# A change to a kernel

A Trainium2 kernel in raw Bass. Each change is traced through the code before it is run; then its result is given, and at the end why.

## The inputs

The reference program's inputs, by name, type and shape:

~~~text
x: float32 [6250, 128]
src: int32 [100000]
dst: int32 [100000]
edge_type_32: int32 [100000]
node_type_16: int32 [6250]
L0_gnn_Wk: float32 [2, 16, 128, 128]
L0_gnn_Wq: float32 [2, 16, 128, 128]
L0_gnn_Wv: float32 [2, 16, 128, 128]
L0_gnn_Wa: float32 [2, 16, 128, 128]
L0_gnn_Watt: float32 [2, 8, 32, 16, 16]
L0_gnn_Wmsg: float32 [2, 8, 32, 16, 16]
L0_gnn_pri: float32 [2, 8, 32]
L0_gnn_skip: float32 [2, 16]
L0_gnn_ln_g: float32 [2, 128]
L0_gnn_ln_b: float32 [2, 128]
L0_gnn_ff_w: float32 [128, 128]
L0_gnn_ff_b: float32 [128]
~~~

## The kernel

This version passes the check below. Parts that the changes do not touch are left out, as marked.

~~~python
import numpy as np
import concourse.bass as bass
from concourse import mybir
from contextlib import ExitStack
P = 128
N, E, D, H, HS, RT, NT, L = 6250, 100000, 128, 8, 16, 32, 16, 2
NTILES = -(-N // P)
NPAD = NTILES * P
SORTED_TILES = NTILES - 1 + NT
GROUP = 4
GROUPS = SORTED_TILES // GROUP
ETILES = -(-E // P)
# ... lines 13 to 37 left out
READY, TILE, READ, WEIGH = range(STEP_WORDS)
# ... lines 39 to 49 left out
PARTS = len(X_PART)
Z_BANK, OUT_BANK = (1, 7), (3, 4)
IN_BANK, QKV_BANK, SPREAD_BANK, TABLE_BANK, TABLE_BANKS = 0, 1, (2, 3), 4, 4
KV_RING = 4
# ... lines 54 to 71 left out
def gnn_kernel(nc, x, src, dst, etype, ntype, Wk, Wq, Wv, Wa, Watt, Wmsg, pri, skip, ln_g, ln_b, ff_w, ff_b, out):
# ... lines 73 to 76 left out
    with ctx:
        def sb(name, shape, dt):
            return ctx.enter_context(nc.sbuf_tensor(name, shape, dt))
        def sem(name):
            return ctx.enter_context(nc.semaphore(name))
# ... lines 82 to 97 left out
        w_parts = dram("relation_weight_parts", [L, 2, 3, H, HS, RT * HS], BF16)
# ... lines 99 to 139 left out
        w_rel = spare[:, 0:4096].bitcast(BF16).rearrange("p (k n) -> p k n", k=2 * H)
        x_spread = spare[:, 4096:6144].bitcast(BF16).rearrange("p (r k w d) -> p r k w d", r=2, k=2 * H, w=PARTS)
        kv_left = spare[:, 6144:6144 + 4 * D].rearrange("p (r k d) -> p r k d", r=2, d=HS)
        arena = sb("arena", [P, 6656], F32)
        zero_words = one_less_alpha[:, :]
        rel_f = [region_a[:, 13050:13050 + 1024], arena[:, 0:1024]]
        rel_p = [[whole[:, at:at + 512].bitcast(BF16) for whole, at in places]
                 for places in (((region_a, 9900), (region_a, 10412), (region_a, 10924)), ((arena, 1024), (arena, 3072), (arena, 3584)))]
        hot_lo = arena[:, 0:NTILES * P // 2].bitcast(BF16).rearrange("p (c e) -> p c e", c=NTILES)
        hot_hi = arena[:, 3136:3136 + NTILES * SORTED_TILES].bitcast(BF16).rearrange("p (c k i) -> p c k i", c=NTILES, k=2)
        tile_is_type = arena[:, 4 * GROUP * D:4 * GROUP * D + SORTED_TILES * NT].rearrange("p (i t) -> p i t", t=NT)
        def take(whole, base, words, pattern, **sizes):
            return whole[:, base:base + words].rearrange(pattern, **sizes), base + words
        group_of = dict(pattern="p (a b) -> p a b", a=GROUP)
        pairs = dict(pattern="p (r a b) -> p r a b", r=2, a=GROUP)
        g_inT, o = take(arena, 0, GROUP * D, **group_of)
        g_th, o = take(arena, o, GROUP * D, **group_of)
        g_h, o = take(arena, o, GROUP * D, **group_of)
# ... lines 158 to 164 stand in the diff
        ring = lambda n, words: dict(pattern="p (r a b) -> p r a b", r=n, a=GROUP, b=words)
        o_in, o = take(region, 0, RING * GROUP * SUMC, **ring(RING, SUMC))
        o_res, o = take(region, o, RING * GROUP * D, **ring(RING, D))
        o_x, o = take(region, o, RING * GROUP * D, **ring(RING, D))
        o_inT, o = take(region, o, 2 * GROUP * D, **ring(2, D))
        o_th, o = take(region, o, 2 * GROUP * D, **ring(2, D))
        o_h, o = take(region, o, 3 * GROUP * D, **ring(3, D))
        o_hn, o = take(region, o, 2 * GROUP * D, **ring(2, D))
        o_hnT, o = take(region, o, 2 * GROUP * D, **ring(2, D))
        o_y, o = take(region, o, 3 * GROUP * D, **ring(3, D))
        o_out, o = take(region, o, 2 * GROUP * D, **ring(2, D))
        hn_shift, o = take(region, o, 2 * GROUP, "p (r t) -> p r t", r=2)
        junk2 = sb("junk2", [1, 1], F32)
        bn_in = sb("bn_in", [P, 2, GROUP, 6], F32)
        mean_var = sb("mean_var", [P, 2, GROUP, 2], F32)
        var_eps = sb("var_eps", [P, 2, 2, GROUP], F32)
        rstd = sb("rstd", [P, 2, 2, GROUP], F32)
        out_mean_var = sb("out_mean_var", [P, 2, GROUP, 2], F32)
        out_shift = sb("out_shift", [P, 2, GROUP], F32)
        onehots, o = take(arena, 0, ONEHOT_RING * QUAD * P, "p (r s e) -> p r s e", r=ONEHOT_RING, s=QUAD)
        score, o = take(arena, o, 2 * BLOCK * H, "p (r s h) -> p r s h", r=2, h=H)
        masked, o = take(arena, o, BLOCK * H, "p (i j h) -> p i j h", i=PER_CHUNK, h=H)
        first_seg, o = take(arena, o, CLEN, "p e -> p e")
        last_seg, o = take(arena, o, CLEN, "p e -> p e")
        bwd, o = take(arena, o, CLEN, "p e -> p e")
        edge_max, o = take(arena, o, CLEN, "p e -> p e")
        below_max, o = take(arena, o, BLOCK * H, "p (s h) -> p s h", h=H)
        places_words = arena[:, o:o + DST_RING * QUAD * P // 2]
        edge_places = places_words.bitcast(BF16).rearrange("p (r e) -> p r e", r=DST_RING)
        flags, o = take(arena, o + DST_RING * QUAD * P // 2, 4 * CLEN, "p (r k e) -> p r k e", r=2, k=2)
        row_words, o = take(arena, o, 2 * CHUNKS * H, "p n -> p n")
        carry_words, o = take(arena, o, 2 * H * (CHUNKS + 1), "p (n h j) -> p n h j", n=2, h=H)
# ... lines 197 to 205 left out
        bank = [ctx.enter_context(nc.psum_tensor(f"bank{i}", [P, 512], F32)) for i in range(8)]
# ... lines 207 to 216 left out
        slot_rows_ready, slot_rows_in = sem("slot_rows_ready"), sem("slot_rows_in")
        slot_calc, slot_T, slot_copied, flags_stored = sem("slot_calc"), sem("slot_T"), sem("slot_copied"), sem("flags_stored")
        prep_done, nodes_ready, types_known = sem("prep_done"), sem("nodes_ready"), sem("types_known")
        layer_const_in, alpha_exp, layer_const_ready = sem("layer_const_in"), sem("alpha_exp"), sem("layer_const_ready")
        weights_in = sem("weights_in")
        rel_in, rel_scaled, rel_cast, rel_left = sem("rel_in"), sem("rel_scaled"), sem("rel_cast"), sem("rel_left")
        parts_stored, w_rel_in = [sem(f"parts_stored{w}") for w in range(3)], sem("w_rel_in")
        pad_rows_stored = sem("pad_rows_stored")
        gathered = [sem(f"gathered{i}") for i in range(2)]
        res_in = [sem(f"res_in{i}") for i in range(2)]
        stored = [sem(f"stored{i}") for i in range(2)]
        agg_in = [sem(f"agg_in{i}") for i in range(2)]
        rows_loaded = [sem(f"rows_loaded{i}") for i in range(RING)]
        agg_zeroed = sem("agg_zeroed")
        in_ready, hn_shifted, y_ready = sem("in_ready"), sem("hn_shifted"), sem("y_ready")
        scattered = [sem(f"scattered{i}") for i in range(2)]
        inT_psum, inT_ready, z_psum, tanh_done = sem("inT_psum"), sem("inT_ready"), sem("z_psum"), sem("tanh_done")
# ... lines 234 to 240 stand in the diff
        q_in = [sem(f"q_in{i}") for i in range(4)]
        table_psum, stage_act, stage_dve = sem("table_psum"), sem("stage_act"), sem("stage_dve")
        table_stored = [sem(f"table_stored{i}") for i in range(STAGES)]
        rows_in = [sem(f"rows_in{r}") for r in range(ROW_RING)]
        rows_ready = sem("rows_ready")
        onehot_ready, onehotT_ready = sem("onehot_ready"), sem("onehotT_ready")
        places_stored = sem("places_stored")
        places_in = [sem(f"places_in{i}") for i in range(DST_RING)]
        q_psum, prod_ready, score_ready = sem("q_psum"), sem("prod_ready"), sem("score_ready")
        flags_in = [sem(f"flags_in{i}") for i in range(2)]
        masked_ready, masked_T, scans_ready, fwd_ended = sem("masked_ready"), sem("masked_T"), sem("scans_ready"), sem("fwd_ended")
        chunk_rows, carry_ready, carry_T, max_ready, max_T = (sem("chunk_rows"), sem("carry_ready"), sem("carry_T"),
                                                              sem("max_ready"), sem("max_T"))
        below_ready, exp_ready, lower_ready, rescale_psum = (sem("below_ready"), sem("exp_ready"), sem("lower_ready"),
                                                             sem("rescale_psum"))
        lower_exp, exp_kept = sem("lower_exp"), sem("exp_kept")
        cross_ready = sem("cross_ready")
# ... lines 258 to 348 left out
        def shifted(i, par, n):
            return i + (par + n) // 2, (par + n) % 2
        def is_pair(i):
            return not isinstance(i, int) or 0 <= i < GROUPS // 2
        class Block:
            def __init__(self, turn, at):
                self.turn, self.at, self.b = turn, at, TURN * turn + at
                self.par, self.half = at % 2, (TURN // 2) * turn + at // 2
                self.known = isinstance(turn, int)
                self.real = not self.known or 0 <= self.b < NBLOCKS
            def shift(self, n):
                return Block(self.turn, self.at + n)
            def quad(self, l, q):
                return self.b * QPB + (l * NQUADS + q)
        def ahead(block_, q, n):
            return (block_, q + n) if q + n < QPB else (block_.shift(1), q + n - QPB)
# ... lines 365 to 370 left out
        def late_quad(block_, q, first):
            return (block_.shift(-1), q - first) if q >= first else (block_.shift(-2), q - first + QPB)
        def wait(eng, semaphore, value):
            if not (isinstance(value, int) and value <= 0):
                eng.wait_ge(semaphore, value)
# ... lines 376 to 378 left out
            def step(self, instruction):
                instruction.then_inc(self.semaphore, 1)
                self.n = self.n + 1
                return self.n
            def wait(self, upto=None):
                self.eng.wait_ge(self.semaphore, self.n if upto is None else upto)
        def repeat(eng, count, body, chain=None):
# ... lines 386 to 395 left out
        class Tile:
            def __init__(self, n):
                self.n, self.j, self.g = n, n % GROUP, n // GROUP
                self.k, self.par, self.gpar = n % KV_RING, n % 2, self.g % 2
                self.real = 0 <= n < SORTED_TILES
            def shift(self, n):
                return Tile(self.n + n)
# ... lines 403 to 414 left out
        TILES = SORTED_TILES
# ... lines 416 to 421 left out
        def _(sp):
# ... lines 423 to 455 left out
            for h in range(H):
                sp.dma_start(rel_pri[h * HS:(h + 1) * HS, 0, :], pri[0, h:h + 1, :].to_broadcast([HS, RT])).then_inc(rel_in, 16)
# ... lines 458 to 465 left out
            def load_relations(l):
                for k, w in enumerate((Watt, Wmsg)):
                    for h in range(H):
                        sp.dma_start(rel_f[l][h * HS:(h + 1) * HS, k * RT * HS:(k + 1) * RT * HS].rearrange("d (t o) -> d t o", o=HS),
                                     w[l, h].rearrange("t d o -> d t o")).then_inc(rel_in, 16)
                for h in range(H):
                    sp.dma_start(rel_pri[h * HS:(h + 1) * HS, l, :], pri[l, h:h + 1, :].to_broadcast([HS, RT])).then_inc(rel_in, 16)
            def store_parts(l):
                for w in range(3):
                    sp.wait_ge(rel_cast, 3 * l + w + 1)
                    for k in range(2):
                        sp.dma_start(w_parts[l, k, w].rearrange("h d n -> (h d) n"),
                                     rel_p[l][w][:, k * RT * HS:(k + 1) * RT * HS]).then_inc(parts_stored[w], 16)
            def relation_weights(l):
                for w in range(3):
                    sp.wait_ge(parts_stored[w], 32 * (l + 1))
                    for k, s in ((k, s) for s in range(PARTS) if W_PART[s] == w for k in range(2)):
                        sp.dma_start(w_rel[s * HS:(s + 1) * HS, k * H:(k + 1) * H, :],
# ... lines 484 to 527 left out
            def attend(l):
# ... lines 529 to 543 left out
                for k in range(KV_RING):
                    sp.wait_ge(q_scattered[k], 16 * (TILES // KV_RING) * (l + 1))
                if l == 0:
                    sp.wait_ge(pad_rows_stored, 16)
                sp.wait_ge(table_psum, 2 * H * TILES * (l + 1))
                for k, part in enumerate(Q_PARTS):
                    sp.dma_start(q_rows[:, part], q_dram.rearrange("(c p) d -> p c d", p=P)[:, part]).then_inc(q_in[k], 16)
                for par in range(2):
                    sp.wait_ge(stored[par], 16 * HALF_GROUPS * (l + 1))
# ... lines 553 to 574 left out
            for par in range(2):
                sp.wait_ge(scattered[par], 64 * HALF_GROUPS)
        @block.gpsimd
        def _(pool):
# ... lines 579 to 585 left out
            for c in range(SCOLS):
                pool.indirect_dma_start(out=srow[:, c].rearrange("p k e -> p (k e)"), out_offset=None, in_=edge_rows,
                                        in_offset=bass.IndirectOffsetOnAxis(ap=slot_et_i[:, c:c + 1], axis=0)).then_inc(slot_rows_in, 16)
            def left_of(l, n):
                pool.wait_ge(rel_cast, 3 * l + n + 1)
                nc.gpsimd.tensor_tensor(rel_f[l], rel_f[l], rel_p[l][n], ALU.subtract).then_inc(rel_left, 1)
            pool.wait_ge(nodes_ready, 1)
            def fused(l):
                def gather_piece(tile):
                    g, t = tile.g, tile.j
                    if t == 0:
                        wait(pool, hnT_psum, g - 1)
                        wait(pool, stored[g % 2], 16 * (g // 2))
                    pool.indirect_dma_start(out=g_hn[:, g % 2, t], out_offset=None, in_=x,
                                            in_offset=bass.IndirectOffsetOnAxis(ap=gather_node[:, tile.n:tile.n + 1], axis=0)
                                            ).then_inc(gathered[g % 2], 16)
                def gather_agg(g):
                    pool.wait_ge(node_sums_stored, NODES_DONE)
                    wait(pool, inT_psum, g - 1)
                    for t in range(GROUP):
                        n = g * GROUP + t
                        pool.indirect_dma_start(out=g_in[:, g % 2, t], out_offset=None, in_=agg_nodes,
                                                in_offset=bass.IndirectOffsetOnAxis(ap=gather_node[:, n:n + 1], axis=0)
                                                ).then_inc(agg_in[g % 2], 16)
                def power(g):
# ... lines 611 to 631 stand in the diff
                    pool.wait_ge(stage_dve, V * (l * TILES + tile.n + 1))
                    pool.indirect_dma_start(out=table.rearrange("(n t) d -> n (t d)", t=RT),
                                            out_offset=bass.IndirectOffsetOnAxis(ap=scatter_node[:, tile.n:tile.n + 1], axis=0),
                                            in_=stage[:, tile.n % STAGES].rearrange("p t n -> p (t n)"), in_offset=None,
                                            bounds_check=N - 1, oob_is_err=False).then_inc(table_stored[tile.n % STAGES], 16)
                for tile in STEPS + [Tile(SORTED_TILES)]:
                    if tile.shift(-1).real:
                        store_table(tile.shift(-1))
                    if l and tile.j == 3 and 0 <= tile.g + 2 < GROUPS:
                        power(tile.g + 2)
                    if tile.shift(2).real:
                        split_kv(tile.shift(2))
                        store_q(tile.shift(2))
                    if l == 0 and tile.n in REL_LEFT:
                        left_of(1, REL_LEFT.index(tile.n))
                    if l and tile.j == 1 and tile.group(3).real:
                        gather_agg(tile.g + 3)
                    coming = tile.shift(2 * GROUP + 2)
                    if l == 0 and coming.real:
                        gather_piece(coming)
            def finish():
# ... lines 653 to 662 left out
                def scatter(g):
                    pool.wait_ge(out_ready, g + 1)
                    for t in range(GROUP):
                        n = g * GROUP + t
                        pool.indirect_dma_start(out=out, out_offset=bass.IndirectOffsetOnAxis(ap=scatter_node[:, n:n + 1], axis=0),
                                                in_=o_out[:, g % 2, t], in_offset=None, bounds_check=N - 1, oob_is_err=False
# ... lines 669 to 674 left out
            def attend(l):
                for r in range(STAGES):
                    pool.wait_ge(table_stored[r], 16 * stage_uses(r) * (l + 1))
                def gather(quad):
# ... lines 679 to 683 left out
                    for s in range(QUAD):
# ... lines 685 to 687 left out
                        pool.indirect_dma_start(out=rows[:, r, s], out_offset=None, in_=table,
                                                in_offset=bass.IndirectOffsetOnAxis(ap=key_of[:, n:n + 1], axis=0)
# ... lines 690 to 694 left out
                def store_sums(c):
                    pool.indirect_dma_start(out=agg_dram, out_offset=bass.IndirectOffsetOnAxis(ap=place_row[:, c:c + 1], axis=0),
                                            in_=sums[:, c], in_offset=None,
# ... lines 698 to 719 left out
        def _(act):
            chain = Chain(act, act_chain)
            act.wait_ge(type_in, 32)
            for k, w in enumerate((Watt, Wmsg)):
                for h in range(H):
                    act.dma_start(rel_f[0][h * HS:(h + 1) * HS, k * RT * HS:(k + 1) * RT * HS].rearrange("d (t o) -> d t o", o=HS),
# ... lines 726 to 728 left out
            def cast_of(l, n):
# ... lines 730 to 733 left out
                nc.scalar.copy(rel_p[l][n], rel_f[l]).then_inc(rel_cast, 1)
# ... lines 735 to 747 left out
            def fused(l):
                if l:
                    layer_constants(0)
                def evict(tile, heads):
                    r, stored_ = stage_free(l, tile)
                    wait(act, table_stored[r], stored_)
                    for k in heads:
                        act.wait_ge(table_psum, 2 * H * (l * TILES + tile.n) + k + 1)
                        nc.scalar.copy(stage[:, r, :, k * HS:(k + 1) * HS],
                                       bank[TABLE_BANK + k % TABLE_BANKS][:, :].rearrange("p (t o) -> p t o", t=RT)).then_inc(stage_act, 1)
                def turn_hn(tile):
                    act.wait_ge(hnT_psum, l * GROUPS + tile.g + 1)
                    wait(act, qkv_psum, l * TILES + tile.n)
                    nc.scalar.copy(g_hnT, by_tile(bank[SPREAD_BANK[1]])).then_inc(hnT_ready, 1)
                def keep_qkv(tile):
                    act.wait_ge(qkv_psum, l * TILES + tile.n + 1)
                    for half in range(2):
# ... lines 765 to 773 stand in the diff
                    nc.scalar.copy(g_inT, by_tile(bank[IN_BANK])).then_inc(inT_ready, 1)
                def gate(tile):
                    act.wait_ge(z_psum, tile.g + 1)
                    wait(act, z_used, tile.g)
                    nc.scalar.activation(g_th, by_tile(bank[IN_BANK]), ACT.Tanh, scale=0.5).then_inc(tanh_done, 1)
                def step(tile):
                    if l == 0 and tile.n in PREP_GATES:
                        act.wait_ge(prep_done, PREP_GATES.index(tile.n) + 1)
                    coming = tile.group(2)
                    if tile.real:
                        evict(tile, ACT_HEADS[0:2])
                    if tile.j == 1 and tile.group(1).real:
                        turn_hn(tile.group(1))
                    if l and tile.j == 3 and tile.group(3).real and tile.n != -1:
                        turn_in(tile.group(3))
                    if l and tile.j == 0 and coming.real:
                        gate(coming)
                    if tile.real:
                        evict(tile, ACT_HEADS[2:4])
                    if tile.shift(2).real:
                        keep_qkv(tile.shift(2))
                    if l and tile.j in (1, 2) and coming.g >= 2 and coming.real:
                        scale_res(0, g_res, coming.g, coming.gpar, coming.g // 2, (2 * tile.j - 2, 2 * tile.j - 1))
                    if tile.real:
                        evict(tile, ACT_HEADS[4:6])
                    if l == 0 and tile.n in REL_CAST:
                        cast_of(1, REL_CAST.index(tile.n))
                    if tile.real:
                        evict(tile, ACT_HEADS[6:])
                    if l and tile.n == -1:
                        turn_in(tile.group(3))
# ... lines 805 to 810 left out
            def finish():
# ... lines 812 to 819 left out
                def turn_in(g):
                    act.wait_ge(inT_psum, GROUPS + g + 1)
                    wait(act, z_psum, GROUPS + g - 1 if g >= 2 else 0)
                    nc.scalar.copy(o_inT[:, g % 2], by_tile(bank[0])).then_inc(inT_ready, 1)
# ... lines 824 to 859 left out
            def attend(l):
# ... lines 861 to 872 left out
                def step(block_, q):
                    marked = late_quad(block_, q, FIRST_WEIGHED)
                    before = block_.shift(-1)
                    if q == FIRST_WEIGHED and before.real:
                        act.wait_ge(below_ready, before.b + (l * NBLOCKS + 1))
                        wait(act, weighted, before.quad(l, 0))
                        nc.scalar.activation(bank[EXP_BANK][:, 0:BLOCK * H].rearrange("p (s h) -> p s h", s=BLOCK), below_max[:, :, :],
                                             ACT.Exp).then_inc(exp_ready, 1)
                    if marked[0].real:
                        exponentials(*marked)
                    if q == FIRST_WEIGHED and before.real:
                        act.wait_ge(lower_ready, before.b + (l * NBLOCKS + 1))
                        nc.scalar.activation(lower[:, :], lower[:, :], ACT.Exp).then_inc(lower_exp, 1)
                    if marked[0].real:
                        mark(*marked)
# ... lines 888 to 890 left out
                for par in range(2):
                    act.wait_ge(stored[par], 16 * HALF_GROUPS * (l + 1))
# ... lines 893 to 912 left out
        def _(pe):
# ... lines 914 to 955 left out
            def fused(l):
# ... lines 957 to 959 left out
                def build(tile, heads):
                    for k in heads:
                        if k % H == 0:
                            pe.wait_ge(spreadT_ready[k // H], l * TILES + tile.n + 1)
                        used = l * TILES + tile.n if k >= TABLE_BANKS else l * TILES + tile.n - 1
# ... lines 965 to 968 left out
                def turn_hn(tile, before):
                    if l:
                        pe.wait_ge(hn_ready, tile.g + 1)
                    else:
                        pe.wait_ge(gathered[tile.gpar], 64 * (tile.g // 2) + 64)
                    wait(pe, spreadT_ready[1], l * TILES + before.n + 1)
                    for t in range(GROUP):
                        ins = nc.tensor.transpose(bank[SPREAD_BANK[1]][:, t * P:(t + 1) * P], g_hn[:, tile.gpar, t], ident[:, :])
                    ins.then_inc(hnT_psum, 1)
                def turn_spread(tile, half):
                    pe.wait_ge(spread_ready, l * TILES + tile.n + 1)
                    wait(pe, spreadT_ready[half], l * TILES + tile.n)
                    if half == 1 and tile.j == 2 and tile.group(1).real:
                        pe.wait_ge(hnT_ready, l * GROUPS + tile.g + 2)
                    for k in range(H):
                        ins = nc.tensor.transpose(bank[SPREAD_BANK[half]][:, :].bitcast(BF16)[:, k * P:(k + 1) * P],
                                                  x_spread[:, tile.par, half * H + k].rearrange("p w d -> p (w d)"), identb[:, :])
                    ins.then_inc(spread_T[half], 1)
# ... lines 987 to 993 stand in the diff
                    pe.wait_ge(in_ready, tile.g + 1)
                    wait(pe, z_used, tile.g)
                    for t in range(GROUP):
                        ins = nc.tensor.transpose(bank[IN_BANK][:, t * P:(t + 1) * P], g_in[:, tile.gpar, t, H:SUMC], ident[:, :])
                    ins.then_inc(inT_psum, 1)
                def project_in(tile, types):
                    pe.wait_ge(inT_ready, tile.g + 1)
                    for t in range(GROUP):
                        ins = nc.tensor.matmul(bank[IN_BANK][:, t * D:(t + 1) * D], g_inT[:, t],
                                               w_a[:, bass.ds(types[t], 1), :].rearrange("p a n -> p (a n)"), start=True, stop=True)
                    ins.then_inc(z_psum, 1)
                def step(tile):
                    if tile.n == 0:
                        pe.wait_ge(w_rel_in, 16 * 2 * PARTS * (l + 1))
                    new, spread, coming = tile.shift(3), tile.shift(1), tile.group(2)
                    new_types = tile_types(new.n, 1) if new.real else None
                    in_types = tile_types(coming.n, GROUP) if l and tile.j == 0 and coming.real else None
                    if tile.real:
                        build(tile, range(0, 4))
                    if tile.j == 1 and tile.group(1).real:
                        turn_hn(tile.group(1), tile)
                    if l and tile.j == 3 and tile.group(3).real and tile.n != -1:
                        turn_in(tile.group(3))
                    if l and tile.j == 0 and coming.real:
                        project_in(coming, in_types)
                    if tile.real:
                        build(tile, range(4, 8))
                    if spread.real:
                        turn_spread(spread, 0)
                    if tile.real:
                        build(tile, range(8, 12))
                    if new.real:
                        project_qkv(new, new_types)
                    if tile.real:
                        build(tile, range(12, 16))
                    if spread.real:
                        turn_spread(spread, 1)
                    if l and tile.n == -1:
                        turn_in(tile.group(3))
                    if l == 0 and 0 <= tile.n - SLOT_TILE < SCOLS:
                        turn_slots(tile.n - SLOT_TILE)
                    if l == 0 and 0 <= tile.n - SLOT_TILE - SCOLS < 2:
                        turn_columns(tile.n - SLOT_TILE - SCOLS)
# ... lines 1037 to 1081 left out
            def attend(l):
# ... lines 1083 to 1107 left out
                def step(block_, q):
                    before = block_.shift(-1)
                    turn_no = before.b + (l * NBLOCKS + 1)
                    if before.real and q == FIRST_SUMMED:
                        pe.wait_ge(cross_ready, turn_no)
                        nc.tensor.matmul(bank[CHAIN_BANK][:, 0:H], cross_hot[:, :], lower[:, :], start=True, stop=True).then_inc(rescale_psum, 1)
                    late = late_quad(block_, q, FIRST_SUMMED)
                    if late[0].real:
                        sum_quad(*late)
                    if block_.real:
                        coming = ahead(block_, q, Q_AHEAD)
                        if coming[0].real:
                            fetch_q(*coming, slot_tile(block_.b, q + Q_AHEAD))
                    if not before.real:
                        return
                    if q == 0:
                        pe.wait_ge(masked_ready, turn_no)
                        for n in range(PER_CHUNK):
                            ins = nc.tensor.transpose(bank[CHAIN_BANK][:, n * P:(n + 1) * P],
                                                      masked[:, n].rearrange("p j h -> p (j h)"), ident[:, :])
                        ins.then_inc(masked_T, 1)
                    if q == 1:
                        pe.wait_ge(fwd_ended, turn_no)
                        pe.wait_ge(scans_ready, turn_no)
                        by_head = ident[:, :].rearrange("p (j h) -> p h j", h=H)
                        for n, column in enumerate((fwd_end[:, :], first_seg[:, CLEN - 1:CLEN], bwd[:, 0:1], last_seg[:, 0:1])):
                            ins = nc.tensor.matmul(bank[CHAIN_BANK][0:1, n * P:(n + 1) * P].rearrange("o (h j) -> o h j", h=H),
                                                   column, by_head, start=True, stop=True)
                        ins.then_inc(chunk_rows, 1)
                    if q == 2:
                        pe.wait_ge(carry_ready, turn_no)
                        for n in range(2):
                            ins = nc.tensor.matmul(bank[CHAIN_BANK][:, n:n + 1], carry_rows[0:1, n].rearrange("o j h -> o (j h)"),
                                                   ones[0:1, 0:1], start=True, stop=True)
                        ins.then_inc(carry_T, 1)
                    if q == 3:
                        pe.wait_ge(max_ready, turn_no)
                        for n in range(PER_CHUNK):
                            ins = nc.tensor.transpose(bank[CHAIN_BANK][:, n * P:(n + 1) * P], edge_max[:, n * P:(n + 1) * P], ident[:, :])
                        ins.then_inc(max_T, 1)
# ... lines 1148 to 1152 left out
                pe.wait_ge(stage_act, A * TILES * (l + 1))
                pe.wait_ge(stage_dve, V * TILES * (l + 1))
# ... lines 1155 to 1170 left out
        def _(dve):
# ... lines 1172 to 1176 left out
            def scale_relations(l):
                dve.wait_ge(rel_in, 16 * 3 * H * (l + 1))
                link(v.tensor_scalar(rel_pri[:, l], rel_pri[:, l], HS ** -0.5, None, ALU.mult))
                att = rel_f[l][:, 0:RT * HS].rearrange("p (t o) -> p t o", o=HS)
                v.tensor_tensor(att, att, bc(rel_pri[:, l], 2, HS), ALU.mult).then_inc(rel_scaled, 1)
# ... lines 1182 to 1239 left out
            chain.step(v.tensor_tensor(last_of, last_of, full_end, ALU.subtract))
            link(v.tensor_tensor(first_tile, first_tile, tiles_t, ALU.subtract))
# ... lines 1242 to 1295 left out
            def left_of_first(n):
                dve.wait_ge(rel_cast, n + 1)
                v.tensor_tensor(rel_f[0], rel_f[0], rel_p[0][n], ALU.subtract).then_inc(rel_left, 1)
# ... lines 1299 to 1315 left out
            link(v.scalar_tensor_tensor(later_at, tile_of_node, float(SPAN), turn_of, ALU.mult, ALU.subtract))
# ... lines 1317 to 1322 left out
            link(v.tensor_tensor(later_at, later_at, span_no, ALU.subtract))
# ... lines 1324 to 1327 left out
            link(v.scalar_tensor_tensor(slot_quad, slot_no, 1.0 / QUAD, slot_dt, ALU.mult, ALU.subtract))
# ... lines 1329 to 1334 left out
            link(v.tensor_tensor(bounds, starts, iota_free[:, 0:NTILES - 1], ALU.subtract))
            link(v.tensor_tensor(quad_cmp, bc(slot_no[:, 0:2], 2, NTILES - 1), bc(bounds, 1, 2), ALU.subtract))
# ... lines 1337 to 1340 left out
            link(v.tensor_tensor(s_loc, srow[:, :, 0, :], bc(slot_base, 2, P), ALU.subtract))
# ... lines 1342 to 1384 left out
            def divide(messages, total):
                link(v.tensor_scalar(total, total, 1e-30, None, ALU.max))
                link(v.reciprocal(total, total))
                v.tensor_tensor(messages, messages, bc(total, 3, HS), ALU.mult).then_inc(in_ready, 1)
            def statistics(par, kind, tiles, mean_var_, ready):
                for t in range(GROUP):
                    chain.step(v.bn_stats(bn_in[:, par, t, :], tiles(t)))
                chain.wait()
                dve.sem_inc(passed, 1)
                for t in range(GROUP):
                    chain.step(v.bn_aggr(mean_var_[:, par, t, :], bn_in[:, par, t, :]))
                chain.wait()
                v.tensor_scalar(var_eps[:, par, kind], mean_var_[:, par, :, 1], EPS, None, ALU.add).then_inc(ready, 1)
            def fused(l):
                if l:
                    layer_constants(0)
                def evict(tile, heads):
                    r, stored_ = stage_free(l, tile)
                    wait(dve, table_stored[r], stored_)
                    for k in heads:
                        dve.wait_ge(table_psum, 2 * H * (l * TILES + tile.n) + k + 1)
                        v.tensor_copy(stage[:, r, :, k * HS:(k + 1) * HS],
                                      bank[TABLE_BANK + k % TABLE_BANKS][:, :].rearrange("p (t o) -> p t o", t=RT)).then_inc(stage_dve, 1)
                def turn_spread(tile, half):
                    dve.wait_ge(spread_T[half], l * TILES + tile.n + 1)
# ... lines 1410 to 1415 stand in the diff
                def open_gate(tile):
                    z = bank[IN_BANK][:, :].rearrange("p (t d) -> p t d", t=GROUP)
                    wait(dve, hn_ready, tile.g)
                    dve.wait_ge(tanh_done, tile.g + 1)
                    v.scalar_tensor_tensor(g_h, g_th, 1.0, z, ALU.add, ALU.mult).then_inc(z_used, 1)
                def add_res(tile, half):
                    par, g, hh, res = tile.gpar, tile.g, g_h, g_res[:, tile.gpar]
                    dve.wait_ge(z_used, g + 1)
                    dve.wait_ge(res_scaled, 2 * g + (half + 1))
                    for t in (2 * half, 2 * half + 1):
                        chain.step(v.scalar_tensor_tensor(hh[:, t], hh[:, t], half_alpha[:, g * GROUP + t:g * GROUP + t + 1], res[:, t],
                                                          ALU.mult, ALU.add))
                    chain.wait()
                    for t in (2 * half, 2 * half + 1):
                        chain.step(v.bn_stats(bn_in[:, par, t, :], hh[:, t]))
                def variance(tile):
                    par = tile.gpar
                    chain.wait()
                    for t in range(GROUP):
                        chain.step(v.bn_aggr(mean_var[:, par, t, :], bn_in[:, par, t, :]))
                    chain.wait()
                    v.tensor_scalar(var_eps[:, par, 0], mean_var[:, par, :, 1], EPS, None, ALU.add).then_inc(var_ready, 1)
                def centre(tile):
                    par, hh = tile.gpar, g_h
                    dve.wait_ge(rstd_ready, tile.g + 1)
                    for t in range(GROUP):
                        chain.step(v.tensor_scalar(hh[:, t], hh[:, t], mean_var[:, par, t, 0:1], rstd[:, par, 0, t:t + 1],
                                                   ALU.subtract, ALU.mult))
# ... lines 1444 to 1451 left out
                def step(tile):
                    early, late = tile.group(1), tile.group(2)
                    if l == 0 and tile.n == PREP_GATES[1]:
                        dve.wait_ge(flags_stored, 32)
                        dve.wait_ge(places_stored, 16)
                        dve.wait_ge(pad_rows_stored, 16)
                        v.memset(junk2[:, :], 0.0).then_inc(prep_done, 1)
                    if tile.real:
                        turn_spread(tile, 1)
                        evict(tile, DVE_HEADS[0:2])
                    if l == 0 and tile.n == REL_SCALE:
                        scale_relations(1)
                    if l and tile.j == 0 and early.real:
                        scale(early)
                    if l and tile.j == 2 and late.real:
                        add_res(late, 0)
                    if l and tile.j == 3 and late.real:
                        variance(late)
                    if tile.real:
# ... lines 1471 to 1476 stand in the diff
                        offset(early)
                    if l and tile.j == 1 and late.real:
                        open_gate(late)
                    if l and tile.j == 2 and late.real:
                        add_res(late, 1)
                    if tile.real:
                        evict(tile, DVE_HEADS[6:])
                    if l and tile.j == 3 and late.real:
                        centre(late)
                    if l and tile.j == 2 and tile.group(3).real:
                        divide_in(tile.group(3))
                    if l == 0 and 0 <= tile.n - SLOT_TILE - 1 < SCOLS:
                        keep_slots(tile.n - SLOT_TILE - 1)
                    if l == 0 and 0 <= tile.n - SLOT_TILE - 1 - SCOLS < 2:
                        keep_columns(tile.n - SLOT_TILE - 1 - SCOLS)
                for tile in STEPS:
                    step(tile)
            def finish():
# ... lines 1495 to 1511 left out
                def shift(g):
                    dve.wait_ge(rstd_ready, GROUPS + g + 1)
                    wait(dve, hn_ready, GROUPS + g - 1 if g >= 2 else 0)
                    v.scalar_tensor_tensor(hn_shift[:, g % 2], mean_var[:, g % 2, :, 0], -1.0, rstd[:, g % 2, 0],
                                           ALU.mult, ALU.mult).then_inc(hn_shifted, 1)
# ... lines 1517 to 1530 left out
                for i in range(-4, GROUPS + 1):
                    if real(i + 1):
                        shift(i + 1)
# ... lines 1534 to 1541 left out
            def attend(l):
# ... lines 1543 to 1555 left out
                def head_sums(block_, q):
                    quad = block_.quad(l, q)
                    dve.wait_ge(prod_ready, quad + 1)
                    v.tensor_reduce(score[:, block_.par, q * QUAD:(q + 1) * QUAD, :],
                                    bank[Q_BANK[q_place(block_, q)]][:, :].rearrange("p (s h o) -> p s h o", s=QUAD, h=H),
                                    AX.X, ALU.add).then_inc(score_ready, 1)
                def weigh(block_, q, read):
# ... lines 1563 to 1566 left out
                    v.tensor_tensor(part[:, :, H:SUMC].rearrange("p s (h o) -> p s h o", h=H), msg,
                                    bc(bank[EXP_BANK][:, q * QUAD * H:(q + 1) * QUAD * H].rearrange("p (s h) -> p s h", s=QUAD), 3, HS),
# ... lines 1569 to 1584 left out
                def scale_crossing(b, tile):
# ... lines 1586 to 1591 left out
                    link(v.tensor_tensor(messages, messages, bc(rescale[:, :], 2, HS), ALU.mult))
                def find_maxima(block_, q, place):
                    b, old, half = block_.b + 1, block_.par, block_.half
# ... lines 1595 to 1643 left out
                    if (q, place) == (4, 0):
# ... lines 1645 to 1647 left out
                        v.tensor_tensor(by_half(below_max[:, :, :]), masked[:, :],
                                        bank[CHAIN_BANK][:, 0:CLEN].rearrange("p (i j h) -> p i j h", i=PER_CHUNK, h=H),
                                        ALU.subtract).then_inc(below_ready, 1)
                        chain.step(v.tensor_tensor(lower[:, :], carry_in[0:1, 0, 0, :, 0], bank[CHAIN_BANK][0:1, 0:H], ALU.subtract))
# ... lines 1652 to 1659 left out
                def step(block_, q):
                    late, weigh_next = late_quad(block_, q, FIRST_ADDED), late_quad(block_, q, FIRST_WEIGHED)
                    adding, weighing, before = late[0].real, weigh_next[0].real, block_.shift(-1)
                    if block_.real:
                        multiply(block_, q, rows_read(block_, q), step_words(block_, q, READ, 1, ROW_RING - 1)[0])
                    if adding:
                        tile = step_words(block_, q, TILE, 1, NTILES - 1)[0]
                    if adding and q == FIRST_ADDED:
                        scale_crossing(before.b, tile)
                    weigh_place = 0 if not block_.real and q != FIRST_WEIGHED else 3
                    for place in range(4):
                        if place == 0 and adding:
                            add(*late, tile)
                        if place == weigh_place and weighing:
                            weigh(*weigh_next, step_words(block_, q, WEIGH, 1, ROW_RING - 1)[0])
                        coming = ahead(block_, q, Q_AHEAD + 1)
                        if place == 0 and coming[0].real:
                            turned(*coming)
                        if place == 1 and block_.real:
                            head_sums(block_, q)
                        if before.real:
                            find_maxima(before, q, place)
# ... lines 1682 to 1685 left out
                dve.wait_ge(table_psum, 2 * H * TILES * (l + 1))
# ... lines 1687 to 1726 left out
~~~

## The check

Each version is built for the chip and then run in the instruction-level simulator with its race detector on. The run must end, and the outputs must be finite and agree with the reference within bounds. A version can fail by a data race, a semaphore race, a deadlock, NaN or inf, wrong values, a read of memory that it has not written, or a refusal by the build. The simulator fills memory that was never written with NaN and refuses most reads of bytes that still belong to an earlier tile.

## Change 1, to the kernel above

~~~diff
--- before.py
+++ after.py
@@ -158,7 +158,8 @@
         g_hnT, o = take(arena, o, GROUP * D, **group_of)
         g_hn, o = take(arena, o, 2 * GROUP * D, **pairs)
         g_res, o = take(arena, o, 2 * GROUP * D, **pairs)
-        kvq, o = take(arena, o, KV_RING * 3 * D, "p (r n) -> p r n", r=KV_RING)
+        q_kept, o = take(arena, o, KV_RING * D, "p (r n) -> p r n", r=KV_RING)
+        o += KV_RING * 2 * D
         spread_words, o = take(arena, o, 2 * H * P // 2, "p n -> p n")
         x_spreadT = spread_words.bitcast(BF16).rearrange("p (k n) -> p k n", k=2 * H)
         g_in, o = take(wqf, NT * 4 * D, 2 * GROUP * SUMC, **pairs)
@@ -234,7 +235,8 @@
         var_ready, out_var_ready, rstd_ready = sem("var_ready"), sem("out_var_ready"), sem("rstd_ready")
         hn_ready, res_scaled = sem("hn_ready"), sem("res_scaled")
         hnT_psum, hnT_ready, out_psum, out_ready = sem("hnT_psum"), sem("hnT_ready"), sem("out_psum"), sem("out_ready")
-        qkv_psum, upper_ready, kvq_ready, spread_ready = sem("qkv_psum"), sem("upper_ready"), sem("kvq_ready"), sem("spread_ready")
+        qkv_psum, upper_ready, q_ready, spread_ready = sem("qkv_psum"), sem("upper_ready"), sem("q_ready"), sem("spread_ready")
+        left_ready = sem("left_ready")
         spread_T = [sem(f"spread_T{i}") for i in range(2)]
         spreadT_ready = [sem(f"spreadT_ready{i}") for i in range(2)]
         q_scattered = [sem(f"q_scattered{i}") for i in range(KV_RING)]
@@ -611,21 +613,17 @@
                     pool.wait_ge(var_ready, g + 1)
                     nc.gpsimd.tensor_tensor(rstd[:, g % 2, 0:1], var_eps[:, g % 2, 0:1], minus_half[:, 0:1], ALU.pow).then_inc(rstd_ready, 1)
                 def split_kv(tile):
-                    k = tile.k
-                    pool.wait_ge(kvq_ready, l * TILES + tile.n + 1)
-                    pool.wait_ge(upper_ready, l * TILES + tile.n + 1)
-                    kv = kvq[:, k, D:3 * D].rearrange("p (k d) -> p k d", d=HS)
+                    pool.wait_ge(left_ready, l * TILES + tile.n + 1)
                     left = kv_left[:, tile.par]
                     spread = x_spread[:, tile.par]
-                    chain.step(nc.gpsimd.tensor_tensor(left, kv, spread[:, :, 0, :], ALU.subtract))
-                    chain.wait()
                     chain.step(nc.gpsimd.tensor_copy(spread[:, :, 3:6, :], bc(left, 2, 3)))
                     chain.wait()
                     nc.gpsimd.tensor_tensor(spread[:, :, 6:8, :], bc(left, 2, 2), bc(spread[:, :, 3, :], 2, 2),
                                             ALU.subtract).then_inc(spread_ready, 1)
                 def store_q(tile):
+                    pool.wait_ge(q_ready, l * TILES + tile.n + 1)
                     pool.indirect_dma_start(out=q_dram, out_offset=bass.IndirectOffsetOnAxis(ap=scatter_node[:, tile.n:tile.n + 1], axis=0),
-                                            in_=kvq[:, tile.k, 0:D], in_offset=None,
+                                            in_=q_kept[:, tile.k], in_offset=None,
                                             bounds_check=N - 1, oob_is_err=False).then_inc(q_scattered[tile.k], 16)
                 def store_table(tile):
                     pool.wait_ge(stage_act, A * (l * TILES + tile.n + 1))
@@ -765,9 +763,8 @@
                         wait(act, spread_T[half], l * TILES + tile.n - 1)
                     heads = bank[QKV_BANK][:, D:3 * D].rearrange("p (k d) -> p k d", d=HS)
                     nc.scalar.copy(x_spread[:, tile.par, :, 0:3, :], bc(heads, 2, 3)).then_inc(upper_ready, 1)
-                    wait(act, spread_ready, l * TILES + tile.n + 1 - KV_RING)
                     wait(act, q_scattered[tile.k], 16 * (tile.n // KV_RING) + 16 * (TILES // KV_RING) * l)
-                    nc.scalar.copy(kvq[:, tile.k], bank[QKV_BANK][:, 0:3 * D]).then_inc(kvq_ready, 1)
+                    nc.scalar.copy(q_kept[:, tile.k], bank[QKV_BANK][:, 0:D]).then_inc(q_ready, 1)
                 def turn_in(tile):
                     act.wait_ge(inT_psum, tile.g + 1)
                     wait(act, z_psum, tile.g)
@@ -987,7 +984,8 @@
                 def project_qkv(tile, types):
                     pe.wait_ge(hnT_ready, l * GROUPS + tile.g + 1)
                     wait(pe, upper_ready, l * TILES + tile.n)
-                    wait(pe, kvq_ready, l * TILES + tile.n)
+                    wait(pe, q_ready, l * TILES + tile.n)
+                    wait(pe, left_ready, l * TILES + tile.n)
                     nc.tensor.matmul(bank[QKV_BANK][:, 0:3 * D], g_hnT[:, tile.j],
                                      w_qkv[:, bass.ds(types[0], 1), :].rearrange("p a n -> p (a n)"), start=True, stop=True).then_inc(qkv_psum, 1)
                 def turn_in(tile):
@@ -1410,6 +1408,12 @@
                     wait(dve, table_psum, 2 * H * (l * TILES + tile.n - 1) + (half + 1) * H)
                     v.tensor_copy(x_spreadT[:, half * H:(half + 1) * H, :],
                                   bank[SPREAD_BANK[half]][:, :].bitcast(BF16).rearrange("p (k n) -> p k n", k=H)).then_inc(spreadT_ready[half], 1)
+                def keep_left(tile):
+                    dve.wait_ge(upper_ready, l * TILES + tile.n + 1)
+                    dve.wait_ge(q_ready, l * TILES + tile.n + 1)
+                    wait(dve, spread_ready, l * TILES + tile.n - 1)
+                    heads = bank[QKV_BANK][:, D:3 * D].rearrange("p (k d) -> p k d", d=HS)
+                    v.tensor_tensor(kv_left[:, tile.par], heads, x_spread[:, tile.par, :, 0, :], ALU.subtract).then_inc(left_ready, 1)
                 def divide_in(tile):
                     dve.wait_ge(agg_in[tile.gpar], 64 * (tile.g // 2) + 64)
                     divide(g_in[:, tile.gpar, :, H:SUMC].rearrange("p t (h o) -> p t h o", h=H), g_in[:, tile.gpar, :, 0:H])
@@ -1471,6 +1475,8 @@
                         evict(tile, DVE_HEADS[2:4])
                     if tile.shift(1).real:
                         turn_spread(tile.shift(1), 0)
+                    if tile.shift(2).real:
+                        keep_left(tile.shift(2))
                     if tile.real:
                         evict(tile, DVE_HEADS[4:6])
                     if l and tile.j == 0 and early.real:
~~~

### Trace

1. The diff, hunk by hunk.
- Hunk 1: `kvq` (4 × 384 words) becomes `q_kept` (4 × 128 words) plus a skip `o += KV_RING * 2 * D` in `arena`.
- Hunk 2: `kvq_ready` is renamed `q_ready`; new semaphore `left_ready`.
- Hunk 3: GpSimd `split_kv` waits on `left_ready` only; its subtract into `kv_left` and one `chain.wait()` go. `store_q` gains a wait on `q_ready` and reads `q_kept[:, tile.k]`.
- Hunk 4: ScalarE `keep_qkv` drops the wait on `spread_ready` and copies only `bank[QKV_BANK][:, 0:D]` into `q_kept`.
- Hunk 5: PE `project_qkv` waits on `q_ready` and `left_ready`.
- Hunk 6: new VectorE `keep_left`, reading `bank[1][:, D:3D]` and `x_spread[:, par, :, 0, :]`, writing `kv_left[:, par]`.
- Hunk 7: `keep_left(tile.shift(2))` is called after `turn_spread(tile.shift(1), 0)`.

2. Layout. Old: 4 × 3 × 128 = 1536 words. New: 512 + 1024 = 1536. `spread_words` starts at the same offset. `q_kept` lies inside the bytes of the old `kvq`. Slot k is written by `keep_qkv` of a tile before `store_q` of that tile reads it, through `q_ready`.

3. Operands of `keep_left`. `kv_left` is `spare[:, 6144:6656]` without a bitcast, r=2, d=16: 256 words per parity, shape [P, 16, 16]. `heads` is 256 fp32 columns as [P, 16, 16]. `x_spread[:, par, :, 0, :]` is [P, 16, 16] bf16. The Trainium skill, page "PSUM — Partial Sum Buffer", states that VectorE reads PSUM and may take at most one tensor input from it; here only `heads` is in PSUM and the output is SBUF. Only one input is in SBUF, so the hang of two SBUF inputs in different quadrants cannot arise. The value is the fp32 bank content minus its bf16 copy; the old `kv` was an fp32 copy of the same columns, so the result is unchanged.

4. Bank 1 has three users now. Can VectorE read it while ScalarE does? The same page counts two engines on one bank and quadrant as a collision, reads against reads included. With TILES = 49 − 1 + 16 = 64, take l=0, tile 5. PE matmul raises `qkv_psum` to 6. ScalarE waits `qkv_psum ≥ 6`, copies to `x_spread` (`upper_ready` 6), copies to `q_kept` (`q_ready` 6). `keep_left` waits `upper_ready ≥ 6` and `q_ready ≥ 6`, both attached to the copies themselves. So both ScalarE reads are complete and the matmul is complete before VectorE reads. The next PE write, tile 6, waits `upper_ready`, `q_ready`, `left_ready ≥ 6`. ScalarE's next read of the bank follows `qkv_psum ≥ 7`. The bank passes PE → ScalarE → VectorE → PE with a wait at each handover. For l=1, tile 0, the matmul waits `left_ready ≥ 64`, the last tile of layer 0.

5. `kv_left[:, par]`, reuse. Tile n writes the half that tile n−2 used. The GpSimd readers of tile n−2 are the `tensor_copy` (followed by `chain.wait()`) and the final subtract, which raises `spread_ready` to n−1. `wait(dve, spread_ready, l * TILES + tile.n - 1)` asks for exactly that: n=0 gives −1 and n=1 gives 0 (skipped, no earlier user in this loop), n=2 gives 1 (tile 0), n=63 gives 62 (tile 61), l=1, n=0 gives 63 (tile 62, parity 0), l=1, n=1 gives 64 (tile 63). The earlier VectorE write of the same half is ordered through `left_ready` → GpSimd → `spread_ready`.

6. `x_spread`. `keep_left` reads w=0 of parity n%2 after `upper_ready ≥ n+1`. Can ScalarE overwrite it for tile n+2 too early? `keep_qkv(n+2)` waits `qkv_psum ≥ n+3`; that matmul waits `left_ready ≥ n+2`, which implies tile n's subtract is done.

7. Waits removed from `split_kv`: `kvq_ready` and `upper_ready`. GpSimd writes `spread[:, :, 3:6]` and `6:8` for tile n, which PE's `turn_spread` of tile n−2 read. The chain: `spread_T[half] ≥ n−1` is waited in `keep_qkv` before its first copy, `upper_ready` n+1 is waited in `keep_left`, `left_ready` n+1 in `split_kv`. The order holds through completions. PE's `turn_spread(n)` waits `spread_ready ≥ n+1`, which through the same chain implies w=0:3 is written. The removed `chain.step` and `chain.wait()` leave `Chain.n` consistent, since it counts steps made; the read of `left` they guarded is now guarded by `left_ready`.

8. Wait removed from ScalarE: `spread_ready ≥ n+1−4` guarded GpSimd's read of `kvq`. GpSimd compute no longer reads that ring. The only reader is the scatter DMA, guarded by `q_scattered[k] ≥ 16 * (n // 4)`: tile 5, k=1, waits 16, the scatter of tile 1; l=1, tile 1 waits 256 = 16 scatters of slot 1. `store_q` had relied on the wait in `split_kv`; it now carries `q_ready ≥ n+1` itself.

9. Can the new waits close a cycle? Step s on each engine:
- PE: build(s, 0..11), `turn_spread(s+1, 0)`, `project_qkv(s+3)`, build(s, 12..15), `turn_spread(s+1, 1)`.
- `project_qkv(s+3)` needs `left_ready ≥ s+3`, i.e. `keep_left(s+2)`, in VectorE step s.
- Ahead of it in that step: `turn_spread(s, 1)` needs `spread_T[1]` from PE step s−1; `turn_spread(s+1, 0)` needs `spread_T[0] ≥ s+2` and `table_psum ≥ 16s+8`, both issued on PE before `project_qkv`; `evict` of `DVE_HEADS[0:4]`.
- `keep_left(s+2)` needs `keep_qkv(s+2)` in ScalarE step s, behind `evict` of `ACT_HEADS[0:4]`, needing `qkv_psum ≥ s+3` from PE step s−1, and `spread_ready ≥ s+1` from GpSimd step s−2.
- `split_kv(s+2)` in GpSimd step s sits behind `store_table(s−1)`, which needs the evictions of step s−1 only, and `power(g+2)`, which needs `variance`, placed ahead of `keep_left` in the same VectorE step. Its result is needed by `turn_spread(s+2, 0)` in PE step s+1. `centre`, which waits on `power`, comes after `keep_left`.

10. The one open point is whether `DVE_HEADS[0:4]` holds a head k ≥ 12, which PE builds only after `project_qkv`. The definition of `DVE_HEADS` and the waits of `build` (lines 965 to 968) are left out. The printed order places `turn_spread(s+1, 0)`, tied to `table_psum ≥ 16s+8`, right after `DVE_HEADS[2:4]`, with slices [4:6] and [6:] still to come; nothing printed shows a cycle.

11. Edges. Both `keep_qkv` and `keep_left` are called under `tile.shift(2).real` over `STEPS`, so `left_ready` rises 64 times a layer, once per tile, from one engine; each wait value names one increment. First trips: `project_qkv(0)` in step −3 waits 0, `keep_left(0)` in step −2 follows it. Last: `keep_left(63)` in step 61. Later users of bank 1 (`Z_BANK`, attention) are in lines left out; `table_psum ≥ 16 * 64` implies tile 63's spread and hence `keep_left(63)` done. For `w_rel`, neighbour in `spare`, the ranges 0:4096 and 6144:6656 are disjoint.

12. Weighing. No fault was found. The riskiest new access is VectorE's read of bank 1 beside ScalarE and PE, closed by `dve.wait_ge(q_ready, l * TILES + tile.n + 1)` on one side and `wait(pe, left_ready, l * TILES + tile.n)` on the other. A residual chance of deadlock hangs on the unprinted head split. The forecast is a pass.

Verdict before the run: it passes the check (chance of passing: 85 in 100).

### Result

The version passed the check. It also gave the right result on a Trainium2 chip.

## Why change 1 passed

A near version failed with a data race:

~~~text
PsumBankConflict: PSUM bank conflict (core 0): DVE READ(bank1) and the earlier Activation READ(bank1) both use PSUM bank 1, partitions 0-31, and nothing orders them: the earlier instruction is Activation instruction #23 and engine DVE is only synchronized with Activation instructions through #22.
Prior Instruction I-13979 : ACT TensorCopy out=[dt.float32@arena_set+4096:[[6656, 128], [1, 128]]] in=[dt.float32@bank1_set:[[512, 128], [1, 128]]]  update:S[q_ready]++1
[cut]
~~~

From that version to this one:

~~~diff
--- before.py
+++ after.py
@@ -1411,4 +1411,5 @@
                 def keep_left(tile):
                     dve.wait_ge(upper_ready, l * TILES + tile.n + 1)
+                    dve.wait_ge(q_ready, l * TILES + tile.n + 1)
                     wait(dve, spread_ready, l * TILES + tile.n - 1)
                     heads = bank[QKV_BANK][:, D:3 * D].rearrange("p (k d) -> p k d", d=HS)
~~~

The change makes VectorE a third user of `bank[QKV_BANK]`. `keep_left` reads columns `D:3 * D`, while ScalarE's second copy in `keep_qkv` reads columns `0:D` into `q_kept`. The columns are disjoint, but the bank is the same. The Trainium skill, page "PSUM — Partial Sum Buffer", states the deciding rule. Two engines on one bank and quadrant at once collide, read against read and on disjoint columns too, and the chip raises an error and returns wrong data.

`dve.wait_ge(q_ready, l * TILES + tile.n + 1)` keeps the two reads apart. `q_ready` rides on ScalarE's last read of the bank for that tile. `wait(pe, left_ready, l * TILES + tile.n)` then holds back the next matmul.

The near version lacks only the `q_ready` wait. Its VectorE is ordered through the `upper_ready` copy, likely the message's Activation #22, and not through #23. I-13979 is the `q_kept` copy: it reads 128 columns of `bank1`, carries `update:S[q_ready]++1`, and writes `arena_set+4096`. That offset is 4 × 512 + 2 × 1024 words, slot 0 of `q_kept`. The message and the skill page agree. The kernel before the change needed no such wait, since in the printed lines only ScalarE read the bank between the `project_qkv` matmuls of a layer. The near version on the chip: not run.

The trace in hindsight. The forecast was right. Step 4 decided it. It named the read-against-read bank rule and closed it with the waits on `upper_ready` and `q_ready`, and the near version fails without the second. One detail of step 9 is false. Its PE list puts `build(s, 8..11)` ahead of `turn_spread(s+1, 0)`, while the code calls `build(tile, range(8, 12))` after it. Both stand before `project_qkv(s+3)`, so the argument holds. Step 9's list of what stands ahead of `keep_left` also leaves out the waits at `PREP_GATES[1]` and `scale_relations(1)` in layer 0 and `scale(early)` and `add_res(late, 0)` in layer 1. Step 10 rested on the unprinted `DVE_HEADS` and the unprinted waits of `build`. The finished simulator run and the correct chip result settle that no cycle forms. Step 11 left the later users of bank 1 to left-out lines, and the race detector found nothing there. Step 11 also assumed the range of `STEPS`, which is not printed.

To carry over. When a change adds a second engine as reader of a PSUM bank, check that its read is ordered with the other engine's accesses to the same bank and quadrant, by a wait on the semaphore of the other engine's last access for the tile or through a chain of waits, even where both only read and the columns differ. Check also that the next matmul into the bank waits for the new reader.
